# A change to a kernel

A Trainium2 kernel in raw Bass. Each change is traced through the code before it is run; then its result is given, and at the end why.

## The inputs

From the reference program:

~~~python
kernel_name = 'mk_prb_d1_jaxref_r8_7519e2'
~~~

The reference program's inputs, by name, type and shape:

~~~text
L0_attn_x: float32 [4, 1024, 128]
L0_attn_rby: float32 [3]
L0_attn_Wq: float32 [128, 128]
L0_attn_bq: float32 [128]
L0_attn_Wk: float32 [128, 128]
L0_attn_bk: float32 [128]
L0_attn_Wv: float32 [128, 128]
L0_attn_bv: float32 [128]
L0_attn_Wo: float32 [128, 128]
L0_attn_bo: float32 [128]
L0_attn_ln_gamma: float32 [128]
L0_attn_ln_beta: float32 [128]
L0_ffn_gate_w: float32 [128, 8]
L0_ffn_gate_b: float32 [8]
L0_ffn_w1: float32 [8, 128, 512]
L0_ffn_b1: float32 [8, 512]
L0_ffn_w2: float32 [8, 512, 128]
L0_ffn_b2: float32 [8, 128]
~~~

## The kernel

This version passes the check below. Parts that the changes do not touch are left out, as marked.

~~~python
from contextlib import ExitStack
import concourse.bass as bass
from concourse import mybir
F32 = mybir.dt.float32
BF16 = mybir.dt.bfloat16
F32R = mybir.dt.float32r
ALU = mybir.AluOpType
ACT = mybir.ActivationFunctionType
AX_X = mybir.AxisListType.X
P = 128
B, S, D = 4, 1024, 128
H, DK = 16, 8
NT = S // P
E, F = 8, 512
FT = F // P
CH = 512
NC = S // CH
U = 4
NG = H // U
NU = B * NG
NW = NU * NC
PARTS = 3
PROD = PARTS * PARTS * DK
KR = 96
KR2 = KR + PARTS
RING = 4
HALF = 2 * S
ITEMS = 16
LEAD = 3
PI = 3.14159265358979
PI_DOWN = 3.1415925
TILES = E * FT
CHUNKS = B * NC
LAG = 2
PARTS_STORES = PARTS * NG * 16
TAIL_STEPS = 16
TENSION = abs(1.0 - 1.0)
PHASE = 0.1
EPS_ADAPTIVE = 0.1 * 1.2246467991473532e-16
ROUND = 1.5 * 2.0 ** 23
TWO_PI_HI = 6.28125
TWO_PI_LO = 6.283185307179586 - 6.28125
class Chain:
    def __init__(self, eng, sem):
        self.eng, self.sem, self.n, self.base, self.outer = eng, sem, 0, 0, []
    def done(self, ins):
        ins.then_inc(self.sem, 1)
        self.n += 1
    def settle(self):
        self.eng.wait_ge(self.sem, self.base + self.n)
    def link(self, ins):
        self.done(ins)
        self.settle()
    def turn(self, i, per_turn):
        self.outer.append((self.base, self.n, per_turn))
        self.base = self.base + i * per_turn
    def end_turns(self, turns):
        self.base, start, per_turn = self.outer.pop()
        assert self.n - start == per_turn, (self.n - start, per_turn)
        self.n = start + turns * per_turn
def row(vec, n=P):
    return vec.partition_broadcast(n)
def build(nc, x, rby, wqT, bq, wkT, bk, wvT, bv, woT, bo, gamma, beta, gate_w, gate_b, w1, b1T, w2, b2T,
          ident_in, freq, pos, rank_in, out):
    with ExitStack() as whole:
        def sb(ctx, name, shape, dt=F32):
            return ctx.enter_context(nc.sbuf_tensor(name, shape, dt))
        def sem(name):
            return whole.enter_context(nc.semaphore(name))
        qk_parts = nc.dram_tensor("qk_parts", (2, NU, PARTS, DK, U, S), BF16, kind="Internal").ap()
        mask_rows = nc.dram_tensor("mask_rows", (B, E, S), BF16, kind="Internal").ap()
        xp_rows = nc.dram_tensor("xp_rows", (B, S, D), F32, kind="Internal").ap()
        attn_sums = nc.dram_tensor("attn_sums", (2, B, P, S), F32, kind="Internal").ap()
        bank = whole.enter_context(nc.psum_tensor("bank", [P, 8, CH], F32))
        X = sb(whole, "X", [P, B * NT, D])
        V = sb(whole, "V", [P, B * NT, D])
        ident = sb(whole, "ident", [P, P])
        wo = sb(whole, "wo", [P, D])
        bo_row = sb(whole, "bo_row", [P, D])
        gam_row = sb(whole, "gam_row", [P, D])
        beta_row = sb(whole, "beta_row", [P, D])
        coef = sb(whole, "coef", [P, 16])
        RED, BLUE, YELLOW, QSCALE, LN_EPS, OUT_FACTOR, DEN2, ROOT, TMP, GAM = (coef[:, i:i + 1] for i in range(10))
        vectors_in = sem("vectors_in")
        weights_in = sem("weights_in")
        experts_in = sem("experts_in")
        x_in = [sem(f"x_in{b}") for b in range(B)]
        setup_done = sem("setup_done")
        q_scaled = sem("q_scaled")
        pe_ready = sem("pe_ready")
        centred = sem("centred")
        root_ready = sem("root_ready")
        var_ready = sem("var_ready")
        std_ready = sem("std_ready")
        angle_ready = sem("angle_ready")
        sine_ready = sem("sine_ready")
        dve_chain = sem("dve_chain")
        act_chain = sem("act_chain")
        pool_chain = sem("pool_chain")
        xn_ready = sem("xn_ready")
        xp_ready = sem("xp_ready")
        xn_turned = sem("xn_turned")
        xp_turned = sem("xp_turned")
        xnT_ready = sem("xnT_ready")
        xpT_ready = sem("xpT_ready")
        gate_ready = sem("gate_ready")
        q_ready = sem("q_ready")
        k_ready = sem("k_ready")
        v_ready = sem("v_ready")
        xn_split = sem("xn_split")
        xp_stored = sem("xp_stored")
        q_read = sem("q_read")
        k_read = sem("k_read")
        v_read = sem("v_read")
        q_rest = sem("q_rest")
        k_rest = sem("k_rest")
        q_second = sem("q_second")
        k_second = sem("k_second")
        q_parts = sem("q_parts")
        k_parts = sem("k_parts")
        q_stored = sem("q_stored")
        k_stored = sem("k_stored")
        mask_ready = sem("mask_ready")
        mask_turned = sem("mask_turned")
        maskT_ready = sem("maskT_ready")
        mask_stored = sem("mask_stored")
        mask_spread = sem("mask_spread")
        prob_in = sem("prob_in")
        prob_exp = sem("prob_exp")
        high_ready = sem("high_ready")
        low_ready = sem("low_ready")
        hid_ready = sem("hid_ready")
        hid_relu = sem("hid_relu")
        hid_split = sem("hid_split")
        hid_used = sem("hid_used")
        sum_read = sem("sum_read")
        acc_ready = sem("acc_ready")
        acc_turned = sem("acc_turned")
        base_ready = sem("base_ready")
        beta_added = sem("beta_added")
        late_in = sem("late_in")
        ones_set = sem("ones_set")
        blank_ready = sem("blank_ready")
        pads_first = sem("pads_first")
        pads_rest = sem("pads_rest")
        unit_in = sem("unit_in")
        item_ready = sem("item_ready")
        item_read = sem("item_read")
        max_ready = sem("max_ready")
        max_turned = sem("max_turned")
        maxT_ready = sem("maxT_ready")
        maxT_parts = sem("maxT_parts")
        max_in = sem("max_in")
        logits_ready = sem("logits_ready")
        exp_out = sem("exp_out")
        v_staged = sem("v_staged")
        av_done = sem("av_done")
        sums_out = sem("sums_out")
        sums_stored = sem("sums_stored")
        sums_in = sem("sums_in")
        outT_ready = sem("outT_ready")
        proj_ready = sem("proj_ready")
        xpb_ready = sem("xpb_ready")
        y_ready = sem("y_ready")
        row_var = sem("row_var")
        row_std = sem("row_std")
        row_scale = sem("row_scale")
        row_norm = sem("row_norm")
        gam_done = sem("gam_done")
        result_ready = sem("result_ready")
        tail_chain = sem("tail_chain")
        result_out = sem("result_out")
        tail_in = [sem(f"tail_in{b}") for b in range(B)]
        tail_xp = [sem(f"tail_xp{b}") for b in range(B)]
        def two_banks(i):
            return bank[:, i:i + 2, :].rearrange("p c s -> p (c s)")
        with ExitStack() as experts:
            W1H = sb(experts, "W1H", [P, E, F], F32R)
            W2H = sb(experts, "W2H", [P, E, F], F32R)
            W1L = sb(experts, "W1L", [P, E, F], F32R)
            W2L = sb(experts, "W2L", [P, E, F], F32R)
            B1 = sb(experts, "B1", [P, E, FT])
            B2 = sb(experts, "B2", [P, E])
            XTH = sb(experts, "XTH", [P, B * S], F32R)
            XTL = sb(experts, "XTL", [P, B * S], F32R)
            with ExitStack() as one:
                wq, wk, wv = (sb(one, n, [P, D]) for n in ("wq", "wk", "wv"))
                gw = sb(one, "gw", [P, E])
                gb_row = sb(one, "gb_row", [P, E])
                bv_row = sb(one, "bv_row", [P, D])
                bqk = sb(one, "bqk", [P, 2])
                rden = sb(one, "rden", [P, D // 2])
                posc = sb(one, "posc", [P, NT])
                ang = sb(one, "ang", [P, NT, D // 2])
                turns_ = sb(one, "turns_", [P, NT, D // 2])
                pe_ = sb(one, "pe_", [P, NT, D])
                bn = sb(one, "bn", [P, B * NT, 6])
                mean_var = sb(one, "mean_var", [P, B * NT, 2])
                stat = sb(one, "stat", [P, 3, B * NT])
                var, std, rstd = (stat[:, i, :] for i in range(3))
                xc = sb(one, "xc", [P, NT, D])
                xs = sb(one, "xs", [P, NT, D])
                xnT = sb(one, "xnT", [P, S])
                xpT = sb(one, "xpT", [P, S])
                q32 = sb(one, "q32", [P, S])
                k32 = sb(one, "k32", [P, S])
                parts = sb(one, "parts", [P, 2, PARTS, S], BF16)
                gate = sb(one, "gate", [P, 8, NT, E])
                few = sb(one, "few", [P, 8, NT])
                order = sb(one, "order", [P, E])
                mask = sb(one, "mask", [P, NT, E])
                maskT = sb(one, "maskT", [E, S], BF16)
                raw = sb(one, "raw", [P, 2, E // B, F])
                half_sin = turns_
                def tiles(t, b):
                    return t[:, bass.ds(b * NT, NT), :]
                def spread(t):
                    return t.unsqueeze(2).to_broadcast([P, NT, E])
                ranks = order[:].unsqueeze(1).to_broadcast([P, NT, E])
                with nc.Block() as block:
                    @block.sync
                    def _(sp):
# ... lines 223 to 229 left out
                        def move(b, first=False):
                            if not first:
                                sp.wait_ge(low_ready, 2 * b)
                            pair = bass.ds(b * (E // B), E // B)
# ... lines 234 to 260 left out
                    def _(act):
# ... lines 262 to 273 left out
                        def front(b, first=False):
                            if not first:
                                act.wait_ge(gate_ready, b)
                                act.wait_ge(xn_split, b)
# ... lines 278 to 284 left out
                            act.wait_ge(q_scaled, 1)
                            if not first:
                                act.wait_ge(q_parts, b)
                                act.wait_ge(q_stored, b * PARTS_STORES)
# ... lines 289 to 291 left out
                            nc.scalar.activation(parts[:, 0, 0, :], two_banks(4), ACT.Identity, bias=bqk[:, 0:1],
                                                 scale=QSCALE).then_inc(q_read, 1)
                            if not first:
                                act.wait_ge(k_parts, b)
                                act.wait_ge(k_stored, b * PARTS_STORES)
# ... lines 297 to 303 left out
                            nc.scalar.copy(parts[:, 1, 1, :], k32[:]).then_inc(k_second, 1)
                            if not first:
                                act.wait_ge(mask_stored, b * 16)
                            act.wait_ge(mask_turned, b + 1)
                            nc.scalar.copy(maskT[:], bank[0:E, 6:8, :].rearrange("p c s -> p (c s)")).then_inc(maskT_ready, 1)
                            if not first:
                                act.wait_ge(low_ready, 2 * b)
                            act.wait_ge(experts_in, b * (3 * 16) + 3 * 16)
# ... lines 312 to 318 left out
                    def _(dve):
# ... lines 320 to 368 left out
                        def normalise(b, first=False):
                            if not first:
                                dve.wait_ge(xn_turned, b)
                                dve.wait_ge(xp_ready, b)
                            at = bass.ds(b * NT, NT)
                            v.tensor_tensor(xc[:], tiles(X, b), mean_var[:, at, 0:1].to_broadcast([P, NT, D]),
                                            ALU.subtract).then_inc(centred, 1)
                            dve.wait_ge(centred, b + 1)
                            v.tensor_tensor(xc[:], xc[:], stat[:, 2, at].unsqueeze(2).to_broadcast([P, NT, D]),
                                            ALU.mult).then_inc(xn_ready, 1)
                        GATE_STEPS = 16
# ... lines 380 to 415 left out
                        with dve.Fori(0, B - 1) as b:
                            ch.turn(b, GATE_STEPS)
                            front(b)
                            ch.end_turns(B - 1)
                        front(B - 1, ahead=False)
                    @block.gpsimd
                    def _(pool):
                        tt = nc.gpsimd.tensor_tensor
                        def encode(b, first=False):
                            pool.wait_ge(xn_ready, b + 1)
                            if not first:
                                pool.wait_ge(xp_turned, b)
                                pool.wait_ge(xp_stored, b * 16)
                            tt(xs[:], xc[:], pe_[:], ALU.add).then_inc(xp_ready, 1)
# ... lines 430 to 448 left out
                    def _(pe):
                        mm, turned = nc.tensor.matmul, nc.tensor.transpose
                        pe.wait_ge(weights_in, 5 * 16)
                        def front(b, first=False):
                            if not first:
                                pe.wait_ge(k_read, 2 * b)
                            pe.wait_ge(xn_ready, b + 1)
                            for t in range(NT):
                                last = turned(bank[:, t // 4, (t % 4) * P:(t % 4 + 1) * P], xc[:, t, :], ident[:])
                            last.then_inc(xn_turned, 1)
                            if not first:
                                pe.wait_ge(v_read, b)
                            pe.wait_ge(xp_ready, b + 1)
                            for t in range(NT):
                                last = turned(bank[:, 2 + t // 4, (t % 4) * P:(t % 4 + 1) * P], xs[:, t, :], ident[:])
                            last.then_inc(xp_turned, 1)
                            if not first:
                                pe.wait_ge(maskT_ready, b)
                            pe.wait_ge(xnT_ready, 2 * b + 2)
# ... lines 468 to 488 left out
            HIDDEN = (0, 1, 6, 7)
            CREDIT_SPLIT, CREDIT_USED, CREDIT_RELU, CREDIT_SUM, CREDIT_BASE = 2, 4, 8, 2, 1
            with ExitStack() as one:
                mask_all = sb(one, "mask_all", [P, 2, E, CH], BF16)
                hid = sb(one, "hid", [P, 2, CH])
                HH = sb(one, "HH", [P, FT, CH], F32R)
                HL = sb(one, "HL", [P, FT, CH], F32R)
                masked = sb(one, "masked", [P, 2, CH])
                acc = sb(one, "acc", [P, CH])
                with nc.Block() as block:
                    @block.sync
                    def _(sp):
                        def load_mask(c):
                            b, half = c >> 1, c & 1
                            if not isinstance(c, int):
                                b = b & (B - 1)
                                sp.compute_val(b)
                                sp.compute_val(half)
                                sp.wait_ge(mask_spread, c * 16)
                                sp.wait_ge(sum_read, (c - 1) * E + CREDIT_SUM)
                            elif c:
                                sp.wait_ge(mask_spread, c * 16)
                            sp.dma_start(mask_all[:, bass.ds(half, 1)].rearrange("p o e s -> p (o e) s"),
# ... lines 512 to 519 left out
                    def _(act):
                        with act.Fori(0, CHUNKS) as c:
                            for j in range(TILES):
                                e, t, n = j // FT, j % FT, c * TILES + j
                                act.wait_ge(hid_ready, n + 1)
                                act.wait_ge(hid_split, n - 1 + CREDIT_SPLIT)
                                act.wait_ge(hid_used, n - 3 + CREDIT_USED)
                                nc.scalar.activation(hid[:, j % 2, :], bank[:, HIDDEN[t], :], ACT.Relu,
                                                     bias=B1[:, e, t:t + 1]).then_inc(hid_relu, 1)
                                nc.scalar.activation(HH[:, t, :], bank[:, HIDDEN[t], :], ACT.Relu,
                                                     bias=B1[:, e, t:t + 1]).then_inc(hid_relu, 1)
                    @block.vector
                    def _(dve):
# ... lines 533 to 538 left out
                        def split(c, j):
                            n = c * TILES + j
                            dve.wait_ge(hid_relu, 2 * n + 2 + CREDIT_RELU)
                            v.tensor_tensor(HL[:, j % FT, :], hid[:, j % 2, :], HH[:, j % FT, :].bitcast(F32),
                                            ALU.subtract).then_inc(hid_split, 1)
                        def take(c, e, first=False):
                            n = c * E + e
                            dve.wait_ge(hid_used, n * FT + FT + CREDIT_USED)
                            if e == 0:
                                dve.wait_ge(mask_spread, c * 16 + 16)
                                if not first:
                                    dve.wait_ge(acc_turned, c)
                            dst = acc[:] if e == 0 else masked[:, e % 2, :]
                            v.scalar_tensor_tensor(dst, bank[:, 2 + e % 2, :], B2[:, e:e + 1],
                                                   mask_all[:, bass.ds(c & 1, 1), e, :].rearrange("p o s -> p (o s)"),
                                                   ALU.add, ALU.mult).then_inc(sum_read, 1)
                        def add(c, e):
                            dve.wait_ge(sum_read, c * E + e + 1 + CREDIT_SUM)
                            if e > 1:
                                dve.wait_ge(acc_ready, c * (E - 1) + e - 1)
                            v.tensor_tensor(acc[:], acc[:], masked[:, e % 2, :], ALU.add).then_inc(acc_ready, 1)
                        def give(c):
                            dve.wait_ge(acc_turned, c + 1)
                            xt = X[:, bass.ds(c * (NT // NC), NT // NC), :]
                            v.tensor_tensor(xt, xt, bank[:, 5, :].rearrange("p (t d) -> p t d", d=D),
                                            ALU.add).then_inc(base_ready, 1)
                        def chunk(c, first=False):
                            for j in range(TILES):
                                e = j // FT
                                split(c, j)
                                if j % FT == 2 and e:
                                    take(c, e - 1, first)
                                if j % FT == 3 and e > 1:
                                    add(c, e - 1)
                                if not first and j == 2:
                                    take(c - 1, E - 1)
                                if not first and j == 3:
                                    add(c - 1, E - 1)
                                if not first and j == 7:
                                    give(c - 1)
                        dve.wait_ge(beta_added, B)
                        chunk(0, first=True)
                        with dve.Fori(1, CHUNKS) as c:
                            chunk(c)
                        take(CHUNKS - 1, E - 1)
                        add(CHUNKS - 1, E - 1)
                        give(CHUNKS - 1)
                    @block.gpsimd
                    def _(pool):
                        for b in range(B):
                            xt = X[:, b * NT:(b + 1) * NT, :]
                            nc.gpsimd.tensor_tensor(xt, xt, beta_row[:].unsqueeze(1).to_broadcast([P, NT, D]),
                                                    ALU.add).then_inc(beta_added, 1)
                    @block.tensor
                    def _(pe):
                        mm, turned = nc.tensor.matmul, nc.tensor.transpose
                        def first_weights(c, j):
                            e, t, n = j // FT, j % FT, c * TILES + j
                            pe.wait_ge(hid_relu, 2 * (n - 3) + CREDIT_RELU)
                            dst, cols, at = bank[:, HIDDEN[t], :], slice(t * P, (t + 1) * P), bass.ds(c * CH, CH)
                            mm(dst, W1H[:, e, cols], XTH[:, at], start=True, stop=False)
                            mm(dst, W1H[:, e, cols], XTL[:, at], start=False, stop=False)
                            mm(dst, W1L[:, e, cols], XTH[:, at], start=False, stop=True).then_inc(hid_ready, 1)
                        def second_weights(c, j):
                            e, t = j // FT, j % FT
                            if t == 0:
                                pe.wait_ge(sum_read, c * E + e - 1 + CREDIT_SUM)
                            pe.wait_ge(hid_split, c * TILES + j + 1 + CREDIT_SPLIT)
                            dst, cols = bank[:, 2 + e % 2, :], slice(t * P, (t + 1) * P)
                            mm(dst, W2H[:, e, cols], HH[:, t, :], start=(t == 0), stop=False)
                            mm(dst, W2H[:, e, cols], HL[:, t, :], start=False, stop=False)
                            last = mm(dst, W2L[:, e, cols], HH[:, t, :], start=False, stop=(t == FT - 1))
                            last.then_inc(hid_used, 1)
                        def turn(c):
                            pe.wait_ge(acc_ready, c * (E - 1) + E - 1)
                            pe.wait_ge(base_ready, c + CREDIT_BASE)
                            for t in range(NT // NC):
                                last = turned(bank[:, 5, t * P:(t + 1) * P], acc[:, t * P:(t + 1) * P], ident[:])
                            last.then_inc(acc_turned, 1)
                        def chunk(c, first=False):
                            for j in range(TILES):
                                first_weights(c, j)
                                if j >= LAG:
                                    second_weights(c, j - LAG)
                                elif not first:
                                    second_weights(c - 1, TILES + j - LAG)
                                if j == 5 and not first:
                                    turn(c - 1)
                        chunk(0, first=True)
                        with pe.Fori(1, CHUNKS) as c:
                            chunk(c)
                        second_weights(CHUNKS - 1, TILES - 2)
                        second_weights(CHUNKS - 1, TILES - 1)
                        turn(CHUNKS - 1)
        STEPS = NT
        WIDE = (4, 5, 0, 1)
        CREDIT_AV, CREDIT_EXP, CREDIT_ITEM, CREDIT_PAIR = STEPS, 2, 2, 1
        CREDIT_MAX, CREDIT_SUMS = PARTS * 16, 2 * U * 16
        UC = U * S
        LOADS = 2 * PARTS
        CREDIT_UNIT = LOADS * 16
        with ExitStack() as two:
            QS = sb(two, "QS", [KR2, RING * UC], BF16)
            KS = sb(two, "KS", [KR2, RING * UC], BF16)
            probs = sb(two, "probs", [P, 2, U, CH])
            VS = sb(two, "VS", [P, STEPS, U, 32])
            row_max = sb(two, "row_max", [P, ITEMS])
            neg_max = sb(two, "neg_max", [P, ITEMS])
            maxT = sb(two, "maxT", [ITEMS, P])
            zeros = sb(two, "zeros", [ITEMS, P])
            max_rest = sb(two, "max_rest", [ITEMS, P])
            max_parts = sb(two, "max_parts", [ITEMS, PARTS, P], BF16)
            sums = sb(two, "sums", [P, 2, CH])
            blank = sb(two, "blank", [KR - PROD, S], BF16)
            one_row = sb(two, "one_row", [PARTS, S], BF16)
            with nc.Block() as block:
                @block.sync
                def _(sp):
                    def ahead(*values):
                        for value in values:
                            if not isinstance(value, int):
                                sp.compute_val(value)
                    def load_unit(u):
                        slot = u & (RING - 1)
                        ahead(slot)
                        cols = bass.ds(slot * UC, UC)
                        sp.wait_ge(unit_in, u * (LOADS * 16) + CREDIT_UNIT)
                        for i in range(PARTS):
                            rows = slice(i * PARTS * DK, (i + 1) * PARTS * DK)
                            sp.dma_start(KS[rows, cols], qk_parts[1, bass.ds(u, 1)].rearrange(
                                "o n d u s -> (o n d) (u s)")).then_inc(unit_in, 16)
                            q = qk_parts[0, bass.ds(u, 1), i].rearrange("o d u s -> (o d) (u s)")
                            sp.dma_start(QS[rows, cols], q.unsqueeze(0).to_broadcast([PARTS, DK, UC])).then_inc(unit_in, 16)
                    def load_max(v):
                        slot = v & (2 * RING - 1)
                        ahead(slot)
                        sp.wait_ge(maxT_parts, v + 2)
                        sp.wait_ge(max_in, v * (PARTS * 16) + CREDIT_MAX)
                        for n in range(PARTS):
                            sp.dma_start(QS[KR + n:KR + n + 1, bass.ds(slot * HALF, HALF)],
                                         max_parts[:, n, :]).then_inc(max_in, 16)
                    def store_sums(w):
                        b, g, c = (w >> 3) & (B - 1), (w >> 1) & (NG - 1), w & (NC - 1)
                        ahead(b, g, c)
                        sp.wait_ge(sums_out, w + 1 + CREDIT_PAIR)
                        sp.wait_ge(sums_stored, w * (U * 16) + CREDIT_SUMS)
                        for u in range(U):
                            dst = attn_sums[:, bass.ds(b, 1), bass.ds(g * (U * DK) + u * DK, DK), bass.ds(c * CH, CH)]
                            sp.dma_start(dst.rearrange("m o d q -> (m o) d q"),
                                         sums[32 * u:32 * u + 2 * DK, bass.ds(c, 1), :]).then_inc(sums_stored, 16)
                    with sp.Fori(0, RING) as u:
                        load_unit(u)
                    with sp.Fori(0, LEAD) as v:
                        load_max(v)
                    load_max(LEAD)
                    with sp.Fori(0, NU - RING) as u:
                        store_sums(2 * u)
                        load_max(2 * u + (LEAD + 1))
                        store_sums(2 * u + 1)
                        ahead((u + RING) & (RING - 1))
                        sp.wait_ge(av_done, u * (NC * STEPS) + (NC * STEPS + CREDIT_AV))
                        load_unit(u + RING)
                        load_max(2 * u + (LEAD + 2))
                    with sp.Fori(2 * (NU - RING), NW - LEAD - 1) as w:
                        store_sums(w)
                        load_max(w + (LEAD + 1))
                    with sp.Fori(NW - LEAD - 1, NW) as w:
                        store_sums(w)
                    sp.wait_ge(sums_stored, NW * (U * 16) + CREDIT_SUMS)
                @block.tensor
                def _(pe):
                    mm = nc.tensor.matmul
                    def max_item(i, v):
                        if i == 0:
                            pe.wait_ge(unit_in, (v >> 1) * (LOADS * 16) + (LOADS * 16 + CREDIT_UNIT))
                        pe.wait_ge(item_read, v * ITEMS + (i - 1 + CREDIT_ITEM))
                        head, tile = i // NT, i % NT
                        at = (v & 7) * HALF + head * S
                        for c in range(NC):
                            last = mm(bank[:, 2 * (i % 2) + c, :], QS[0:KR, bass.ds(at + tile * P, P)],
                                      KS[0:KR, bass.ds(at + c * CH, CH)], start=True, stop=True)
                        last.then_inc(item_ready, 1)
                    def turn_max(v):
                        pe.wait_ge(max_ready, v + 1)
                        nc.tensor.transpose(bank[0:ITEMS, 7, 0:P], neg_max[:], ident[:]).then_inc(max_turned, 1)
                    def logits(w, t, u, wide=False, after_narrow=False):
                        if t == 0 and u == 0:
                            pe.wait_ge(max_in, (w >> 1) * (2 * PARTS * 16) + (2 * PARTS * 16 + CREDIT_MAX))
                        back = U if wide and not (after_narrow and t == 0) else 2
                        pe.wait_ge(exp_out, w * (STEPS * U) + (t * U + u + 1 - back + CREDIT_EXP))
                        at = ((w >> 1) & (RING - 1)) * UC + u * S
                        mm(bank[:, WIDE[u] if wide else 4 + u % 2, :], KS[:, bass.ds(at + t * P, P)],
                           QS[:, bass.ds(at + (w & 1) * CH, CH)], start=True, stop=True).then_inc(logits_ready, 1)
                    def product(w, t):
                        if t == 0:
                            pe.wait_ge(sums_out, w + CREDIT_PAIR)
                        pe.wait_ge(v_staged, (w >> 1) * STEPS + (t + 1))
                        pe.wait_ge(exp_out, w * (STEPS * U) + (t * U + U + CREDIT_EXP))
                        for u in range(U):
                            last = mm(bank[32 * u:32 * u + 32, 6, :], VS[:, t, u, :], probs[:, t % 2, u, :],
                                      start=(t == 0), stop=(t == STEPS - 1))
                        last.then_inc(av_done, 1)
                    def pair(w, items=True, turn=True, before=True):
                        wide = dict(wide=not items, after_narrow=turn)
                        if not items and turn:
                            pe.wait_ge(item_read, NW * ITEMS + CREDIT_ITEM)
                        for t in range(STEPS):
                            logits(w, t, 0, **wide)
                            if items:
                                max_item(2 * t, w + LEAD)
                            logits(w, t, 1, **wide)
                            if t:
                                product(w, t - 1)
                            elif before:
                                product(w - 1, STEPS - 1)
                            logits(w, t, 2, **wide)
                            if turn and t == 1:
                                turn_max(w + (LEAD - 1))
                            if items:
                                max_item(2 * t + 1, w + LEAD)
                            logits(w, t, 3, **wide)
                    pe.wait_ge(pads_first, 2 * 16)
                    for i in range(ITEMS):
                        max_item(i, 0)
                    pe.wait_ge(pads_rest, 3 * 16)
                    with pe.Fori(1, LEAD) as v:
                        for i in range(ITEMS):
                            max_item(i, v)
                            if i == 3:
                                turn_max(v - 1)
                    pair(0, before=False)
                    with pe.Fori(1, NW - LEAD) as w:
                        pair(w)
                    pair(NW - LEAD, items=False)
                    with pe.Fori(NW - LEAD + 1, NW) as w:
                        pair(w, items=False, turn=False)
                    product(NW - 1, STEPS - 1)
                @block.scalar
                def _(act):
                    def pad(dst, src, signal):
                        rows, times = src.shape[0], dst.shape[1] // S
                        act.dma_start(dst.rearrange("p (n s) -> p n s", s=S),
                                      src[:].unsqueeze(1).to_broadcast([rows, times, S])).then_inc(signal, 16)
                    act.wait_ge(blank_ready, 2)
                    for operand in (KS, QS):
                        pad(operand[PROD:KR, 0:UC], blank, pads_first)
                    for operand in (KS, QS):
                        pad(operand[PROD:KR, UC:RING * UC], blank, pads_rest)
                    pad(KS[KR:KR2, :], one_row, pads_rest)
                    def exponentials(w, wide):
                        for t in range(STEPS):
                            act.wait_ge(av_done, w * STEPS + (t - 1 + CREDIT_AV))
                            for u in range(U):
                                act.wait_ge(logits_ready, w * (STEPS * U) + (t * U + u + 1))
                                nc.scalar.activation(probs[:, t % 2, u, :], bank[:, WIDE[u] if wide else 4 + u % 2, :],
                                                     ACT.Exp).then_inc(exp_out, 1)
                    with act.Fori(0, NW - LEAD) as w:
                        exponentials(w, wide=False)
                    with act.Fori(NW - LEAD, NW) as w:
                        exponentials(w, wide=True)
                @block.vector
                def _(dve):
                    v_ = nc.vector
                    v_.memset(blank[:], 0.0).then_inc(blank_ready, 1)
                    v_.memset(one_row[:], 1.0).then_inc(blank_ready, 1)
                    v_.memset(row_max[:, 0:1], 0.0).then_inc(item_read, CREDIT_ITEM)
                    v_.memset(row_max[:, 1:2], 0.0).then_inc(exp_out, CREDIT_EXP)
                    v_.memset(row_max[:, 2:3], 0.0).then_inc(av_done, CREDIT_AV)
                    v_.memset(row_max[:, 3:4], 0.0).then_inc(sums_stored, CREDIT_SUMS)
                    v_.memset(row_max[:, 4:5], 0.0).then_inc(max_in, CREDIT_MAX)
                    v_.memset(row_max[:, 7:8], 0.0).then_inc(unit_in, CREDIT_UNIT)
                    v_.memset(row_max[:, 5:6], 0.0).then_inc(sums_out, CREDIT_PAIR)
                    v_.memset(row_max[:, 6:7], 0.0).then_inc(maxT_parts, 1)
                    def reduce_item(i, v):
                        dve.wait_ge(item_ready, v * ITEMS + (i + 1))
                        v_.tensor_reduce(row_max[:, i:i + 1], two_banks(2 * (i % 2)), AX_X,
                                         ALU.max).then_inc(item_read, 1)
                    def negate(v):
                        dve.wait_ge(item_read, v * ITEMS + (ITEMS + CREDIT_ITEM))
                        v_.tensor_scalar(neg_max[:], row_max[:], -1.0, None, ALU.mult).then_inc(max_ready, 1)
                        dve.wait_ge(max_ready, v + 1)
                    def take_turned(v):
                        dve.wait_ge(max_turned, v + 1)
                        dve.wait_ge(maxT_parts, v + 1)
                        v_.tensor_copy(maxT[:], bank[0:ITEMS, 7, 0:P]).then_inc(maxT_ready, 1)
                    def take_sums(w):
                        dve.wait_ge(av_done, w * STEPS + (STEPS + CREDIT_AV))
                        dve.wait_ge(sums_stored, w * (U * 16) + CREDIT_SUMS - U * 16)
                        v_.tensor_copy(sums[:, bass.ds(w & 1, 1), :].rearrange("p o q -> p (o q)"),
                                       bank[:, 6, :]).then_inc(sums_out, 1)
                    def pair(w, items=True, turn=True, before=True):
                        if before:
                            take_sums(w - 1)
                        for t in range(STEPS):
                            if items:
                                reduce_item(2 * t, w + LEAD)
                            if turn and t == 2:
                                take_turned(w + (LEAD - 1))
                            if items:
                                reduce_item(2 * t + 1, w + LEAD)
                        if items:
                            negate(w + LEAD)
                    for i in range(ITEMS):
                        reduce_item(i, 0)
                    negate(0)
                    with dve.Fori(1, LEAD) as v:
                        for i in range(ITEMS):
                            reduce_item(i, v)
                            if i == 4:
                                take_turned(v - 1)
                        negate(v)
                    pair(0, before=False)
                    with dve.Fori(1, NW - LEAD) as w:
                        pair(w)
                    pair(NW - LEAD, items=False)
                    with dve.Fori(NW - LEAD, NW) as w:
                        take_sums(w)
                @block.gpsimd
                def _(pool):
                    ch = Chain(pool, pool_chain)
                    def stage_v(u, t):
                        pool.wait_ge(av_done, u * (NC * STEPS) + (t + 1))
                        pool.wait_ge(ones_set, 1)
                        at = bass.ds(((u >> 2) & (B - 1)) * NT + t, 1)
                        nc.gpsimd.tensor_copy(VS[:, t, :, 0:DK],
                                              V[:, at, bass.ds((u & (NG - 1)) * (U * DK), U * DK)].rearrange(
                                                  "p o (u d) -> p (o u) d", d=DK)).then_inc(v_staged, 1)
                    def split_max(v):
                        pool.wait_ge(maxT_ready, v + 1)
                        pool.wait_ge(max_in, v * (PARTS * 16) + CREDIT_MAX)
                        pool.wait_ge(ones_set, 1)
                        ch.link(nc.gpsimd.tensor_tensor(max_parts[:, 0, :], maxT[:], zeros[:], ALU.add))
                        ch.link(nc.gpsimd.tensor_tensor(max_rest[:], maxT[:], max_parts[:, 0, :], ALU.subtract))
                        ch.link(nc.gpsimd.tensor_tensor(max_parts[:, 1, :], max_rest[:], zeros[:], ALU.add))
                        nc.gpsimd.tensor_tensor(max_parts[:, 2, :], max_rest[:], max_parts[:, 1, :],
                                                ALU.subtract).then_inc(maxT_parts, 1)
                    nc.gpsimd.memset(zeros[:], 0.0)
                    nc.gpsimd.memset(VS[:], 1.0).then_inc(ones_set, 1)
                    for t in range(STEPS):
                        stage_v(0, t)
                    split_max(0)
                    split_max(1)
                    with pool.Fori(0, NU - 1) as u:
                        ch.turn(u, 2 * 3)
                        split_max(2 * u + 2)
                        stage_v(u + 1, 0)
                        stage_v(u + 1, 1)
                        split_max(2 * u + 3)
                        for t in range(2, STEPS):
                            stage_v(u + 1, t)
                        ch.end_turns(NU - 1)
        with ExitStack() as three:
            numer = sb(three, "numer", [P, B, S])
            denom = sb(three, "denom", [P, B, S])
            XP = sb(three, "XP", [P, B * NT, D])
            outT = sb(three, "outT", [P, 2, S])
            y = sb(three, "y", [P, 2, NT, D])
            result = sb(three, "result", [P, 2, NT, D])
            bn2 = sb(three, "bn2", [P, NT, 6])
            mean_var2 = sb(three, "mean_var2", [P, NT, 2])
            v8, s8, r8, shift = (sb(three, n, [P, 2, NT]) for n in ("v8", "s8", "r8", "shift"))
            with nc.Block() as block:
                @block.sync
                def _(sp):
                    ov = out.rearrange("b (t p) d -> b p t d", p=P)
                    for b in range(B):
                        for m, dst in ((1, denom), (0, numer)):
                            sp.dma_start(dst[:, b, :], attn_sums[m, b]).then_inc(tail_in[b], 16)
                        sp.dma_start(XP[:, b * NT:(b + 1) * NT, :],
                                     xp_rows[b].rearrange("(t p) d -> p t d", p=P)).then_inc(tail_xp[b], 16)
                    for b in range(B):
                        sp.wait_ge(result_ready, b + 1)
                        sp.dma_start(ov[b], result[:, b % 2]).then_inc(result_out, 16)
                        sp.wait_ge(result_out, b * 16 + 16)
                @block.scalar
                def _(act):
                    for b in range(B):
                        act.wait_ge(row_var, b + 1)
                        nc.scalar.activation(s8[:, b % 2], v8[:, b % 2], ACT.Sqrt).then_inc(row_std, 1)
                        act.wait_ge(row_scale, b + 1)
                        for t in range(NT):
                            last = nc.scalar.activation(y[:, b % 2, t, :], y[:, b % 2, t, :], ACT.Identity,
                                                        bias=shift[:, b % 2, t:t + 1], scale=r8[:, b % 2, t:t + 1])
                        last.then_inc(row_norm, NT)
                @block.tensor
                def _(pe):
                    for b in range(B):
                        pe.wait_ge(outT_ready, b + 1)
                        if b >= 2:
                            pe.wait_ge(y_ready, b - 1)
                        for t in range(NT):
                            last = nc.tensor.matmul(bank[:, 2 * (b % 2) + t // 4, (t % 4) * P:(t % 4 + 1) * P],
                                                    outT[:, b % 2, t * P:(t + 1) * P], wo[:], start=True, stop=True)
                        last.then_inc(proj_ready, 1)
                @block.vector
                def _(dve):
                    v = nc.vector
                    ch = Chain(dve, tail_chain)
                    def divide(b):
                        dve.wait_ge(tail_in[b], 32)
                        if b >= 2:
                            dve.wait_ge(proj_ready, b - 1)
                        ch.link(v.reciprocal(denom[:, b, :], denom[:, b, :]))
                        v.scalar_tensor_tensor(outT[:, b % 2, :], numer[:, b, :], OUT_FACTOR, denom[:, b, :],
                                               ALU.mult, ALU.mult).then_inc(outT_ready, 1)
                    def statistics(b):
# ... lines 945 to 959 left out
                    def scale_rows(b):
                        h = b % 2
                        dve.wait_ge(row_std, b + 1)
                        ch.link(v.reciprocal(r8[:, h], s8[:, h]))
                        ch.link(v.tensor_tensor(r8[:, h], r8[:, h], v8[:, h], ALU.mult))
                        ch.link(v.tensor_tensor(r8[:, h], r8[:, h], s8[:, h], ALU.add))
                        ch.link(v.tensor_scalar(r8[:, h], r8[:, h], 0.5, None, ALU.mult))
                        ch.link(v.reciprocal(r8[:, h], r8[:, h]))
                        v.scalar_tensor_tensor(shift[:, h], mean_var2[:, :, 0], -1.0, r8[:, h], ALU.mult,
                                               ALU.mult).then_inc(row_scale, 1)
                        dve.wait_ge(row_scale, b + 1)
                    def gammas(b):
                        h = b % 2
                        dve.wait_ge(row_norm, (b + 1) * NT)
                        v.tensor_tensor(y[:, h], y[:, h], gam_row[:].unsqueeze(1).to_broadcast([P, NT, D]),
                                        ALU.mult).then_inc(gam_done, 1)
# ... lines 976 to 987 left out
                    def residual(b):
                        pool.wait_ge(tail_xp[b], 16)
                        xp = XP[:, b * NT:(b + 1) * NT, :]
                        tt(xp, xp, bo_row[:].unsqueeze(1).to_broadcast([P, NT, D]), ALU.add).then_inc(xpb_ready, 1)
# ... lines 992 to 1000 left out
def kernel(**inputs):
# ... lines 1002 to 1004 left out
    def take(name):
        return np.asarray(inputs[name])
# ... lines 1007 to 1023 left out
    for name, a in laid.items():
        arrays[f"in_{name}"] = np.ascontiguousarray(a)
        args.append(nc.dram_tensor(f"in_{name}", arrays[f"in_{name}"].shape, mybir.dt.from_np(a.dtype),
                                   kind="ExternalInput").ap())
    out = nc.dram_tensor("out_0", (B, S, D), F32, kind="ExternalOutput").ap()
# ... lines 1029 to 1031 left out
~~~

## The check

Each version is built for the chip and then run in the instruction-level simulator with its race detector on. The run must end, and the outputs must be finite and agree with the reference within bounds. A version can fail by a data race, a semaphore race, a deadlock, NaN or inf, wrong values, a read of memory that it has not written, or a refusal by the build. The simulator fills memory that was never written with NaN and refuses most reads of bytes that still belong to an earlier tile.

## Change 1, to the kernel above

~~~diff
--- before.py
+++ after.py
@@ -34,6 +34,7 @@
 LAG = 2
 PARTS_STORES = PARTS * NG * 16
 TAIL_STEPS = 16
+ORDER = "01IPT23I"
 TENSION = abs(1.0 - 1.0)
 PHASE = 0.1
 EPS_ADAPTIVE = 0.1 * 1.2246467991473532e-16
@@ -743,20 +744,21 @@
                         if not items and turn:
                             pe.wait_ge(item_read, NW * ITEMS + CREDIT_ITEM)
                         for t in range(STEPS):
-                            logits(w, t, 0, **wide)
-                            if items:
-                                max_item(2 * t, w + LEAD)
-                            logits(w, t, 1, **wide)
-                            if t:
-                                product(w, t - 1)
-                            elif before:
-                                product(w - 1, STEPS - 1)
-                            logits(w, t, 2, **wide)
-                            if turn and t == 1:
+                            k = 0
+                            for what in (ORDER if items else "01P2T3"):
+                                if what in "0123":
+                                    logits(w, t, int(what), **wide)
+                                elif what == "I":
+                                    max_item(2 * t + k, w + LEAD)
+                                    k += 1
+                                elif what == "P" and t:
+                                    product(w, t - 1)
+                                elif what == "P" and before:
+                                    product(w - 1, STEPS - 1)
+                                elif what == "T" and turn and t == 1:
+                                    turn_max(w + (LEAD - 1))
+                            if "T" not in ORDER and turn and t == 2:
                                 turn_max(w + (LEAD - 1))
-                            if items:
-                                max_item(2 * t + 1, w + LEAD)
-                            logits(w, t, 3, **wide)
                     pe.wait_ge(pads_first, 2 * 16)
                     for i in range(ITEMS):
                         max_item(i, 0)
~~~

### Trace

1. The diff, hunk by hunk.
 - Hunk 1 adds the module constant `ORDER = "01IPT23I"`. It touches no buffer, bank or semaphore.
 - Hunk 2 rewrites the body of the `t` loop in the TensorE `pair`. It drives calls of `logits` (banks 4, 5, or `WIDE`), `max_item` (banks 0 to 3), `product` (bank 6) and `turn_max` (bank 7). Semaphores: `exp_out`, `logits_ready`, `item_read`, `item_ready`, `max_in`, `unit_in`, `av_done`, `sums_out`, `v_staged`, `max_ready`, `max_turned`.
 - The line `if "T" not in ORDER and turn and t == 2:` is added. `T` is in `ORDER`, so it never fires.

2. Expanding the strings. Old trip with items: L0, I(2t), L1, P(t-1), L2, T when t = 1, I(2t+1), L3. New trip: L0, L1, I(2t), P, T, L2, L3, I(2t+1). With `items=False`, "01P2T3" gives L0, L1, P, L2, T, L3, the old order exactly. `k` starts at 0 each trip, so the items are 2t and 2t+1: 0 and 1 at t = 0, 14 and 15 at t = 7. At t = 0, `what == "P" and t` is false and falls to `what == "P" and before`; for `pair(0, before=False)` it falls on to the `T` test and does nothing. No call is lost or doubled, and no wait is removed, since each wait is inside its helper. What changes is three places: L1 ahead of I(2t), T ahead of L2, L3 ahead of I(2t+1).

3. L1 ahead of I(2t). Could L1 wait on something that needs I(2t)? L1 waits `exp_out >= w*32 + (4t + 1 + 1 - 2 + 2)`, or w*32 + 4t + 2, of which 2 are credits: the exponentials through (t-1, 3). ScalarE runs those after `av_done >= w*8 + (t-1) - 1 + 8`, the products through t-3, issued in trip t-2, and after L3 of trip t-1. At t = 0, w = 1: 34, so 32 exponentials, all of pair 0; its last trip needs products through (0, 5), issued in trip 6. Nothing there depends on I(2t). At w = 0, t = 0 the wait is 2, met by the credit alone. Closed by the index arithmetic.

4. I(2t) after L1. `max_item(i, v)` waits `item_read >= v*16 + i + 1`, two of them credits, so items through i-2 must be reduced. For w = 1, i = 0, v = 4: 65, 63 real reductions, through item 14 of v = 3. VectorE does these in pair 0, before `take_sums(0)` of pair 1. So I0 does not need `product(0, 7)`, which still comes after it. I2 at t = 1 needs item 0 of v = 4 reduced; VectorE gets there after `take_sums(0)`, which needs `product(0, 7)`, issued in trip 0. There is no cycle. The last trip, I14, needs item 12, issued as I(2t) in trip 6.

5. I(2t+1) after L3. L3 waits for exponential (t, 1), that is for L1 of the same trip, already issued, and for ScalarE's gate: product t-2, issued in trip t-1. Is an item among these conditions? None is. VectorE may run out of items a little sooner, which only delays it. I(2t+1) keeps its place ahead of the next trip's I(2t+2), so banks alternate 0/1 and 2/3 as `reduce_item` expects, and `item_ready` still counts in item order.

6. P between I(2t) and T. `product(w, t-1)` waits exponentials through (t-1, 3), the same ones L1 has already waited for. `product(w, 0)` in trip 1 also waits `sums_out >= w + 1`, hence `take_sums(w-1)`. VectorE starts pair w with that, gated on `product(w-1, 7)` and `sums_stored` from the store of w-2. SP issues `store_sums(w-2)` behind a `load_max` whose maximum was turned in an earlier pair: for w = 3 the store of 1 stands behind `load_max(4)`, whose maximum is turned in pair 2. Fine. `v_staged` for unit u+1, tile t needs `av_done >= (u+1)*16 + t + 1`, products of pair 2u+1 through t, a whole pair earlier.

7. T ahead of L2. `turn_max(w+2)` waits `max_ready >= w + 3`. `negate(w+2)` closes VectorE's pair w-1, or for w = 0 the last trip of the `LEAD` loop. It needs item 15 of the earlier pair, now the last TensorE call of that pair, and still issued before it. So T can always proceed without L2. `take_turned(w+2)` sits after `reduce_item(4)`; I4 is in trip 2 and T in trip 1, so it is met. Its other wait, `maxT_parts >= w + 3`, wants `split_max(w+1)`: for w = 3 that is `split_max(4)`, behind `stage_v(1, 7)`, which needs `product(1, 7)` in trip 0 of pair 2. No TensorE call it stands before is needed.

8. Overwrites around T. Is `neg_max` rewritten while the transpose reads it? `negate(w+3)` waits for all 16 items of that pair, and items 3 to 15 are still issued after T. The Trainium skill's TensorE page states that MATMULs start and complete in program order and that a PE transpose is a MATMUL, so `item_ready` for item 3 means T has read its operand. Bank 7: the earlier `take_turned` stands before the `negate` in VectorE's strict FIFO queue, and T waits for that `negate`. L2's `exp_out` wait, which T formerly followed, covers only banks 4 and 5, which T does not touch.

9. PSUM sharing. Could the new neighbours collide? L1 and L0 write banks 5 and 4, each gated on the exponential two back. Items write 0 to 3, each gated on the reduction two back. Product writes the four quadrants of bank 6 after `sums_out`. Two matmul groups are never open in one bank × quadrant: bank 6's groups lie in separate quadrants, and the others start and stop in one instruction. Moving them among each other cannot clear another's accumulation bits.

10. Operand slots. `load_unit(u+4)` rewrites a `QS`/`KS` slot after `av_done` reaches products of pair 2u+1 through t = 7. All logits of that pair precede its last product, which is in the next pair's trip 0; items for unit u ran by pair 2u-2. L1 of the next pair now precedes that product by one more position or the same, and reads the slot that its own `w >> 1` names. Item 0's `unit_in` wait asks for unit (w+3)>>1; at w = 5 that is unit 4, needing `product(1, 7)`, long issued.

11. Hand-over to the wide part. `pair(NW - LEAD, items=False)` waits `item_read` for all NW*16 items before using banks 0 and 1. The last narrow pair now ends on item 15 instead of L3; VectorE reduces it without further input from TensorE. L0 and L1 keep `back = 2` at t = 0, unchanged.

12. Semaphore races. The incrementing engines and their orders are the same: `exp_out` by ScalarE after the VectorE credit, `item_read` by VectorE, `av_done` by TensorE after the credit that GpSimd's staging has already seen. No threshold changed. The left-out parts (`front`, `kernel`, `load_mask`, `move`, `statistics`) hold none of the moved calls.

13. Weighing. The change is a permutation of independent, self-guarded calls. The riskiest is T moved before L2, closed by `pe.wait_ge(max_ready, v + 1)` together with item 3 staying after T; next is L1 before I(2t), closed by its `exp_out` wait needing only earlier trips. No fault was found, so the forecast is a pass.

Verdict before the run: it passes the check (chance of passing: 96 in 100).

### Result

The version passed the check.

## Why change 1 passed

A near version deadlocked:

~~~text
DeadlockException: Deadlock detected!
simulate(): machine quiescent with 6 timeline(s) still parked — deadlock:
  The program has branches, so an instruction said to be still to come may never run.
  Core 0: DVE is stuck at I-5343 (EventSemaphore, just before kernel.py:825): max_turned (Sem169) is 31 and must be >= 32. Everything found on this core that adds to it has run; PE I-3713 (Matmult, kernel.py:724) is the last in program order.
  Core 0: PE is stuck at I-6212 (FusedRegOps): max_in (Sem172) is 1536 and must be >= 1584. SP I-2994 (DMACopy, kernel.py:679) adds 16 on each pass of its loop, and SP is stuck in that loop at I-6127; 2 more instructions would add to it.
[cut]
~~~

From that version to this one:

~~~diff
--- before.py
+++ after.py
@@ -746,5 +746,5 @@
                         for t in range(STEPS):
                             k = 0
-                            for what in (ORDER if items else "01P23"):
+                            for what in (ORDER if items else "01P2T3"):
                                 if what in "0123":
                                     logits(w, t, int(what), **wide)
~~~

The change makes the call order in `pair` come from strings, so it could most easily break by dropping a call. One string, `ORDER`, drives the item pairs; a second, "01P2T3", drives the pairs with `items=False`. `turn_max` must run 32 times (`NW` = 16 * 2): v = 0 and 1 in the `LEAD` loop, then v = w + 2 for w = 0 to 29. The last, v = 31, belongs to `pair(NW - LEAD, items=False)`, whose `turn` is True. The line that keeps it is `for what in (ORDER if items else "01P2T3"):`.

The near version had "01P23" there. The guarded `turn_max` at t = 2 could not replace it, because `ORDER` contains T. TensorE then turned 31 maxima. The message has DVE with `max_turned` 31, needing 32: that is `take_turned(31)`. So `split_max(31)` and `load_max(31)` never complete, and `max_in` stays at 48 + 31 * 48 = 1536. TensorE needs 15 * 96 + 96 + 48 = 1584, the `logits` wait at w = 30, likely the second stuck line.

The rule comes from the code: each `take_turned` needs its own `turn_max`. The reordering itself does not deadlock because each helper carries its own waits, and those need only calls issued earlier.

The trace in hindsight. The forecast was right. Step 2 decided it: it expanded "01P2T3" and found no call lost or doubled; steps 3 to 7 then closed the new order.

Step 6 is false in "`sums_stored` from the store of w-2". `take_sums(w-1)` waits for (w-1)*64 + 128 - 64; less the credit of 128 that is (w-2)*64, so w-2 stores, the last being `store_sums(w-3)`. For w = 3 that is the store of 0, which SP issues before `load_max(4)`; the conclusion stands. The recounted thresholds of steps 3, 4, 5, 7 and 10 hold.

Only the last sentence of step 12 speaks of left-out lines; the moved helpers are local to this block's TensorE function, which is printed in full. The pass settles that the new order neither deadlocks nor races in the simulator; a chip run was not run.

To carry over. When a fixed call sequence is replaced by order strings, expand every string for each flag combination, and count the calls of each helper against the waits on its semaphore, the last pair without items included.
